# A change to a kernel

A Trainium2 kernel in raw Bass. Each change is traced through the code before it is run; then its result is given, and at the end why.

## The inputs

The reference program's inputs, by name, type and shape:

~~~text
x: float32 [6250, 128]
src: int32 [106250]
dst: int32 [106250]
edge_attr_128: float32 [106250, 128]
edge_weight: float32 [106250]
L0_gnn_W1: float32 [3, 128, 128]
L0_gnn_b1: float32 [3, 128]
L0_gnn_g1: float32 [3, 128]
L0_gnn_be1: float32 [3, 128]
L0_gnn_W2: float32 [3, 128, 128]
L0_gnn_b2: float32 [3, 128]
L0_gnn_gbn: float32 [2, 128]
L0_gnn_bbn: float32 [2, 128]
L1_gnn_W1: float32 [128, 128]
L1_gnn_b1: float32 [128]
L1_gnn_W2: float32 [128, 128]
L1_gnn_b2: float32 [128]
L2_gnn_W_l: float32 [128, 128]
L2_gnn_b_l: float32 [128]
L2_gnn_W_r: float32 [128, 128]
L2_gnn_gamma: float32 [128]
L2_gnn_beta: float32 [128]
L3_gnn_W_pool: float32 [128, 128]
L3_gnn_b_pool: float32 [128]
L3_gnn_W1_self: float32 [128, 128]
L3_gnn_W1_neigh: float32 [128, 128]
L3_gnn_b1: float32 [128]
L3_gnn_W2_self: float32 [128, 128]
L3_gnn_W2_neigh: float32 [128, 128]
L3_gnn_b2: float32 [128]
~~~

## The kernel

This version passes the check below. Parts that the changes do not touch are left out, as marked.

~~~python
import numpy as np
from contextlib import ExitStack
import concourse.bass as bass
from concourse import mybir
N = 6250
E = 106250
D = 128
GT = 8
G = 2 * -(-E // (2 * 128 * GT))
T = G * GT
EP = T * 128
GE = GT * 128
W = 128
NR = N + 150
BLK = 625
NBLK = N // BLK
TN = 125
TPB = BLK // TN
BIG = 3.0e38
CHUNK = -(-N // (G // 2))
# ... lines 21 to 23 left out
SUBJ = 5
NSUB = 10
NPAN = 4
HALF = 375
TW = SUBJ * BLK
# ... lines 29 to 37 left out
NTILE = N // TN
BPT = TN // ND
BPC = BLK // ND
HOTW = 256
HOT_SIZES = (4, 4, 4, 4, 4, 4, 1)
NHOT = len(HOT_SIZES)
# ... lines 44 to 55 left out
SHARES_TURN = SHARES_FROM + HL // GT
# ... lines 57 to 59 left out
def build_program(nc, a, out):
    F32, I32, BF16, U8 = mybir.dt.float32, mybir.dt.int32, mybir.dt.bfloat16, mybir.dt.uint8
    ALU, ACT, AX = mybir.AluOpType, mybir.ActivationFunctionType, mybir.AxisListType
    ctx = ExitStack()
    with ctx:
        def sb(name, shape, dt=F32):
            return ctx.enter_context(nc.sbuf_tensor(name, shape, dt))
        def sem(name):
            return ctx.enter_context(nc.semaphore(name))
        table = nc.dram_tensor("table", [NR, D], F32).ap()
        start_penalty = nc.dram_tensor("start_penalty", [G, GE], F32).ap()
        counts = nc.dram_tensor("counts", [NBLK, NSUB, 128, TW], U8).ap()
        turned = nc.dram_tensor("turned", [NBLK, 128, NBLK * TW], U8).ap()
# ... lines 73 to 75 left out
        degree_rows = nc.dram_tensor("degree_rows", [2, N], F32).ap()
        F32R = mybir.dt.float32r
        def sb_with(name, shape, also, dt=F32R):
            at = -(-nc.sbuf_base // 32) * 32
            tile = sb(name, *shape)
            return tile, nc.alloc_sbuf_tensor_at(also, [128, tile.shape[1] * 4 // 4], dt, offset=at)
        X, CX = sb_with("X", ([128, N],), "CX")
        HH_at = -(-nc.sbuf_base // 32) * 32
        HH, XH = sb_with("HH", ([128, 6400],), "XH")
        AA = sb("AA", [128, 6400])
        BB, CB = sb_with("BB", ([128, 6400],), "CB")
        H, A, B = HH[:, 0:N + W], AA[:, 0:N + W], BB[:, 0:N]
        DEG, XL = sb_with("DEG", ([128, 6400],), "XL")
        WS = H
        PAN = sb("PAN", [128, 6400])
        gbuf = [PAN[:, b * GT * D:(b + 1) * GT * D].rearrange("p (k f) -> p k f", k=GT) for b in range(2)]
        sel = [PAN[:, (2 + b) * GT * W:(3 + b) * GT * W].rearrange("p (k f) -> p k f", k=GT) for b in range(2)]
        panel = [PAN[:, 1600 * u:1600 * (u + 1)].bitcast(U8)[:, 0:TW] for u in range(NPAN)]
        x_at = HH_at - 4 * N - (-4 * N) % 32
        XR = nc.alloc_sbuf_tensor_at("XR", [128, NTILE * (3 * D + 1)], BF16, offset=x_at)
        x_wide = XR[:, :].rearrange("p (j w) -> p j w", w=3 * D + 1)
        x_parts = x_wide[:, :, 0:3 * D].rearrange("p j (q f) -> p j q f", q=3)
        tail = HH[:, 3376:6400]
        block_q, block_p = (tail[0:BPC, k * NBLK * WIN:(k + 1) * NBLK * WIN].rearrange("p (c e) -> p c e", c=NBLK)
                            for k in range(2))
        agg_rows = [tail[0:TN, 2 * NBLK * WIN + k * D:2 * NBLK * WIN + (k + 1) * D] for k in range(2)]
        win = [PAN[0:BPC, k * 2560:(k + 1) * 2560].bitcast(I32).rearrange("p (c e o) -> p c e o", c=NBLK, o=2)
# ... lines 103 to 111 stand in the diff
        hot = XP2F[:, :].bitcast(BF16).rearrange("p (r k w) -> p r k w", r=HOT_RING, k=4)
        halves = [w[:, :].rearrange("p (j f) -> p j f", f=D) for w in (XH, XL)]
        SSB = sb("SSB", [128, 2 * BLK])
        SS = [SSB[:, b * BLK:(b + 1) * BLK] for b in range(2)]
        ST = [sb(f"ST{b}", [128, TPB, D]) for b in range(2)]
        src_i = sb("src_i", [128, T + 2 * GT], I32)
        dst_f = sb("dst_f", [128, T])
        src_f = sb("src_f", [128, T + 2 * GT])
        flag_i = sb("flag_i", [1, 1], I32)
        keyloc = sb("keyloc", [128, T + GT])
        ew = sb("ew", [128, T + GT])
        is_end = sb("is_end", [128, T], BF16)
        idx_slot = [sb(f"idx_slot{b}", [128, GT], I32) for b in range(2)]
        col_slot = [sb(f"col_slot{b}", [128, GT]) for b in range(2)]
        ident = sb("ident", [128, 128])
        iota = sb("iota", [128, W])
        ones = sb("ones", [128, 128])
        base_i = sb("base_i", [1, G], I32)
        zneed_i = sb("zneed_i", [1, 1], I32)
# ... lines 131 to 138 left out
        rin = sb("rin", [128, N // TN])
        rdeg = sb("rdeg", [128, N // TN])
# ... lines 141 to 163 left out
        scan_rows = scan_rows_flat.rearrange("p (k f) -> p k f", k=GT)
        weighed = B[:, 5 * GE:6 * GE].rearrange("p (k e) -> p k e", k=GT)
        ahead = DEG[:, 0:N]
# ... lines 167 to 176 left out
        x_rows = BB[0:TN, :].rearrange("p (j f) -> p j f", f=D)
        pool_rows = [DEG[0:TN, b * TPB * D:(b + 1) * TPB * D].rearrange("p (j f) -> p j f", f=D) for b in range(2)]
        bias_end = SSB[0:TN, 3 * D:4 * D]
        end_rows_of = [BB[0:TN, d * TPB * D:(d + 1) * TPB * D].rearrange("p (j f) -> p j f", f=D) for d in range(NBLK)]
        lengths = SSB[:, 2 * D:2 * D + N // TN]
        tmp = [PAN[:, 3600 + j * T:3600 + (j + 1) * T] for j in range(3)]
        dst_i, next_i, next_f = tmp[0].bitcast(I32), tmp[1].bitcast(I32), tmp[2]
        least = B[:, 5888:5888 + G]
        far = PAN[0:G, 0:GE]
        dense_in = PAN[0:G, GE:2 * GE]
        beyond = PAN[0:1, 2 * GE:2 * GE + NBLK]
        zneed_f = PAN[0:1, 2 * GE + 16:2 * GE + 17]
# ... lines 189 to 193 left out
        near_w, near_k, same, before, behind = (BB[0:G, j * KRW:(j + 1) * KRW] for j in range(5))
        near_i = near_k.bitcast(I32)
        unit_w = SSB[0:G, 0:GE]
        sums_first = AA[0:TN, N:N + NBLK * TPB]
        sums_rest = SSB[0:TN, 0:(NBLK - 1) * NBLK * TPB].rearrange("p (c j) -> p c j", c=NBLK - 1)
# ... lines 199 to 204 left out
        wpanel = [w.rearrange("p (j d) -> p j d", j=SUBJ)
                  for w in (XP2F[:, :], PAN[:, 3200:6400])]
# ... lines 207 to 232 left out
        pool_ps = PS[:, 1024:1024 + TPB * 128]
        rev_ps = PS[:, 2048:3072]
        loaded_first = sem("loaded_first")
        loaded = sem("loaded")
        dve_chain = sem("dve_chain")
        const_ready = sem("const_ready")
        lohi_ps = sem("lohi_ps")
        lohi_done = sem("lohi_done")
        base_ps = sem("base_ps")
        flag_ps = sem("flag_ps")
        flag_ready = sem("flag_ready")
        general_slots = sem("general_slots")
        general_full = sem("general_full")
        general_used = sem("general_used")
        pen_out = sem("pen_out")
        place_chain = sem("place_chain")
        split_chain = sem("split_chain")
        xp_ready = sem("xp_ready")
        panel_in = [sem(f"panel_in{u}") for u in range(NPAN)]
# ... lines 252 to 258 stand in the diff
        first_at = sem("first_at")
        win_first = [sem(f"win_first{k}") for k in range(2)]
        win_rest = [sem(f"win_rest{k}") for k in range(2)]
        keys_made = sem("keys_made")
        keys_full = sem("keys_full")
        keys_kept = sem("keys_kept")
        hot_ready = sem("hot_ready")
        hot_full = sem("hot_full")
        hot_kept = sem("hot_kept")
        turns_full = sem("turns_full")
        turns_kept = sem("turns_kept")
        agg_made = sem("agg_made")
        agg_kept = sem("agg_kept")
        agg_turned = sem("agg_turned")
        agg_cols = sem("agg_cols")
        tile_full = sem("tile_full")
        tile_kept = sem("tile_kept")
        spare_ready = sem("spare_ready")
        rin_ready = sem("rin_ready")
        rin_out = sem("rin_out")
# ... lines 279 to 374 left out
        def tiles(i, b, ahead=0):
            return bass.ds(i * (2 * GT) + (b + ahead) * GT, GT)
        def bc(col, n):
            return col.to_broadcast([128, n])
# ... lines 379 to 381 left out
        def pool_gather(pool, source):
            for g in range(G):
                if g > 1:
                    pool.wait_ge(rows_weighed, g - 1)
                for k in range(GT):
                    t = g * GT + k
# ... lines 388 to 398 left out
        def cast_slot(v):
            if v % NCAST == 2:
                return CP[0:TN, 0:TW]
            return (CB if v >= 3 * NBLK * NSUB else CX)[0:TN, (v % NCAST) * TW:(v % NCAST + 1) * TW]
        def cast_tile(v):
            return cast_slot(v).rearrange("p (j d) -> p j d", j=SUBJ)
        def cast_to(v):
            return cast_slot(v).rearrange("p (j t f) -> p j t f", j=SUBJ, t=TPB)
        def cast_source(v):
            n, u = 1 + v // (NBLK * NSUB), v % (NBLK * NSUB)
            if n == 3:
                return panel[u % NPAN][0:TN, :].rearrange("p (j t f) -> p j t f", j=SUBJ, t=TPB)
            return panel[u % NPAN][0:TN, :].rearrange("p (t j f) -> p j t f", j=SUBJ, t=TPB)
        def sums_at(c, s):
            return (sums_rest[:, c - 1, s * SUBJ:(s + 1) * SUBJ] if c else sums_first[:, s * SUBJ:(s + 1) * SUBJ])
        def cast_may_start(eng, v):
            n, u = 1 + v // (NBLK * NSUB), v % (NBLK * NSUB)
            eng.wait_ge(panel_in[u % NPAN], 16 * (NBLK * NSUB // NPAN * (n - 1) + u // NPAN + 1))
            if v >= NCAST:
                eng.wait_ge(panel_used, NPAN + NBLK * NSUB + v - NCAST + 1)
        def act_casts(act, n, c, subs):
            for s in subs:
# ... lines 421 to 424 left out
                if n == 2:
                    for j in range(SUBJ):
# ... lines 427 to 431 left out
        def dve_casts(dve, n, c, subs):
            for s in subs:
                if s not in ON_DVE:
                    continue
                v = ((n - 1) * NBLK + c) * NSUB + s
                cast_may_start(dve, v)
                nc.vector.tensor_copy(cast_to(v), cast_source(v)).then_inc(cast_dve, 1)
                if n == 2:
                    nc.vector.tensor_reduce(out=sums_at(c, s), in_=cast_source(v), axis=AX.XY, op=ALU.add
                                            ).then_inc(panel_summed, 1)
        def sp_cast_panels(sp, n):
            for u in range(NBLK * NSUB):
                v = (n - 1) * NBLK * NSUB + u
                last = v - NPAN
                if last < 0:
                    sp.wait_ge(panel_used, NBLK * NSUB + v + 1)
                elif last // (NBLK * NSUB) == 1 and last % NSUB in ON_DVE:
                    sp.wait_ge(panel_summed, cast_done(last)[1] - len(ON_DVE) * NBLK)
                else:
# ... lines 451 to 460 stand in the diff
            def turn_keys(c):
                pe.wait_ge(keys_made, 2 if c else 1)
                if c:
                    pe.wait_ge(keys_kept, c)
                nc.tensor.transpose(keys_ps[0], block_q[:, c, :], ident[0:BPC, 0:BPC])
                nc.tensor.transpose(keys_ps[1], block_p[:, c, :], ident[0:BPC, 0:BPC]).then_inc(keys_full, 1)
            def bundle(t, m):
                g = t * NHOT + m
                ring, to = hot_slot(t, m)
                pe.wait_ge(hot_ready, g + 1)
                if g > 1:
                    pe.wait_ge(hot_kept, g - 1)
                for k in range(HOT_SIZES[m]):
                    last = nc.tensor.matmul(to[:, k, 0:ND * NTILE], hot[:, ring, k, 0:TN],
                                            hot[:, ring, k, 128:128 + ND * NTILE], start=True, stop=True)
                last.then_inc(hot_full, 1)
            def sums_and_turns(t, s):
                if s == 0:
                    pe.wait_ge(hot_kept, NHOT * (t + 1))
# ... lines 480 to 484 left out
                if n > 1:
                    pe.wait_ge(turns_kept, n - 1)
                for k in range(SUBJ):
                    j = s * SUBJ + k
                    nc.tensor.matmul(agg_wide, count_tile[t % 2][:, j, :], x_wide[0:TN, j, :], start=(j == 0),
                                     stop=False)
                    last = nc.tensor.transpose(turn_ps[n % 2][0:TN, k, 0:TN], count_tile[t % 2][:, j, :],
# ... lines 492 to 505 left out
            def linear(t):
                pe.wait_ge(agg_cols, min(t + 2, NTILE))
# ... lines 508 to 513 left out
            for t in range(NTILE + 4):
# ... lines 515 to 517 left out
                for s in range(NSUB):
                    if t < NTILE and s in HOT_AT:
                        bundle(t, HOT_AT[s])
                    if 0 <= t - 1 < NTILE:
                        sums_and_turns(t - 1, s)
                    if s == 3 and 0 <= t - 2 < NTILE:
                        turn_rows(t - 2)
                    if s == 6 and 0 <= t - 3 < NTILE:
                        linear(t - 3)
            pe.wait_ge(tile_kept, NTILE)
            pe.sem_inc(lin_full, NBLK)
            pe.sem_inc(dense_full, NBLK)
        def own_columns(lo):
            return (lo, 1) if lo % 2 == 0 else (lo - 1, 0)
        def add_own_halves(to, tile):
            for t in range(TPB):
                h, lo = (0, t * TN) if t < 3 else (1, t * TN - HALF)
                at, first = own_columns(lo)
                for part in range(2):
                    last = nc.tensor.matmul(to[h][:, at:at + TN + 1], halves[part][0:TN, tile(t), :],
                                            ident_r[0:TN, first:first + TN + 1], start=False,
                                            stop=(part == 1 and t in (2, 4)))
            return last
        def pe_dense(pe, n, lin, terms, ready, taken=None, scales=False, own=True, between=None):
# ... lines 542 to 550 left out
            for c in range(NBLK):
# ... lines 552 to 556 left out
                for s in range(NSUB):
# ... lines 558 to 565 left out
                    for j in range(SUBJ):
                        for part in range(2):
                            for h, (lo, w) in enumerate(((0, HALF + 1), (HALF, BLK - HALF))):
                                last = nc.tensor.matmul(wide_ps[b][h][:, 0:w], halves[part][0:TN, s * SUBJ + j, :],
                                                        cast_tile(v)[:, j, lo:lo + w],
                                                        start=(s == 0 and j == 0 and part == 0),
                                                        stop=(not own and s == NSUB - 1 and j == SUBJ - 1
                                                              and part == 1))
# ... lines 574 to 588 left out
        def keep_dense(act, n, i, b):
            act.wait_ge(dense_full, NBLK * n + i * 2 + (b + 1))
            for h, (lo, w) in enumerate(((0, HALF), (HALF, BLK - HALF))):
                at = bass.ds(i * (2 * BLK) + (b * BLK + lo), w)
                last = nc.scalar.activation(A[:, at], dense_ps[b][h], ACT.Copy)
            last.then_inc(dense_taken, 1)
        slices, known_blank = [ZBUILT * ZPARTS], [ZBUILT]
        def blank_slices(act, n):
            while known_blank[0] < slices[0] // ZPARTS:
                act.wait_ge(blanked[known_blank[0]], 16 * ZPARTS)
                act.sem_inc(shares_blank, 1)
                known_blank[0] += 1
            for _ in range(n):
# ... lines 602 to 609 left out
        def spread_degrees(act, which, to, out_sem, spread_sem):
            row = degree_rows[which:which + 1, :]
            act.wait_ge(out_sem, 16)
            act.dma_start(to, bass.AP(row.tensor, row.offset, [[0, 128], [1, N]])).then_inc(spread_sem, 16)
        def act_dense(act, n):
            for c in range(NBLK):
# ... lines 616 to 626 left out
                if n == 2 and c == 0:
                    act.wait_ge(xp_ready, 3 * NBLK)
                    act.dma_start(BB[:, :], a["x_rows"]).then_inc(x_rows_in, 16)
            keep_dense(act, n, (NBLK - 1) // 2, (NBLK - 1) % 2)
            act_linear_chunk(act, 2 * n, NBLK - 1, ACT.Identity, f"L0_b1_{n}", A)
            act.sem_inc(lin_src, NBLK)
# ... lines 633 to 638 left out
                    act.wait_ge(xp_ready, NBLK * (m + 1) + c - 1)
                nc.scalar.activation(SS[c % 2][:, :], B[:, chunk_cols(c)], ACT.Relu, bias=cf[:, 4:5],
                                     scale=cf[:, 3:4]).then_inc(ss_ready, 1)
            act.wait_ge(bn_coef, 2 * m + 2)
            block(0)
            block(1)
            for c in range(NBLK):
                act_row(act, m, c // 2, c % 2)
                if c + 2 < NBLK:
                    block(c + 2)
                if 0 < c < NSUB - 1:
                    act_casts(act, m + 1, 0, (c + 1,))
        def act_build(act):
            def keep_keys(c):
                act.wait_ge(keys_full, c + 1)
                nc.scalar.activation(q_cols(c), keys_ps[0], ACT.Copy)
                nc.scalar.activation(p_cols(c), keys_ps[1], ACT.Copy).then_inc(keys_kept, 1)
            def keep_bundle(t, m):
                g = t * NHOT + m
# ... lines 658 to 664 stand in the diff
                    hot_slot(t, m)[1][:, 0:n, 0:ND * NTILE].rearrange("p k (j d) -> p k j d", d=ND), ACT.Copy
                ).then_inc(hot_kept, 1)
            def keep_turns(t, s):
                n = t * NSUB + s
# ... lines 669 to 675 stand in the diff
                nc.scalar.activation(A[:, t * TN:(t + 1) * TN], turned_ps, ACT.Copy).then_inc(agg_cols, 1)
            def keep_linear(t):
                act.wait_ge(tile_full, t + 1)
                nc.scalar.activation(A[:, t * TN:(t + 1) * TN], tile_ps, ACT.Identity, bias=vec["L0_b1_0"]
                                     ).then_inc(tile_kept, 1)
            keep_keys(0)
            act.wait_ge(loaded, 16 * 3)
            for t in range(NTILE + 4):
                if t == 2:
                    for c in range(1, NBLK):
                        keep_keys(c)
                for s in range(NSUB):
                    if t < NTILE and s in HOT_AT:
                        keep_bundle(t, HOT_AT[s])
                    if 0 <= t - 1 < NTILE:
                        keep_turns(t - 1, s)
                    if s == 4 and 0 <= t - 2 < NTILE:
                        keep_columns(t - 2)
                    if s == 8 and 0 <= t - 3 < NTILE:
                        keep_linear(t - 3)
            act.sem_inc(lin_src, NBLK)
            act.sem_inc(lin_taken, NBLK)
            act.sem_inc(dense_taken, NBLK)
            act.sem_inc(panel_used, NBLK * NSUB)
# ... lines 700 to 726 stand in the diff
        def pool_build(pool):
            pairs = a["pairs"].rearrange("o (e k) -> (o e) k", k=2)
            def window(k, c):
                nc.gpsimd.indirect_dma_start(
                    out=win_to[k][:, c, :], out_offset=None, in_=pairs,
                    in_offset=bass.IndirectOffsetOnAxis(ap=first_i[0:BPC, k, c:c + 1], axis=0)).then_inc(win_rest[k] if c else win_first[k], 16)
            def spare_places():
                nc.gpsimd.iota(lo_spare, pattern=[[128 * SPARE_GAP, T]], base=0, channel_multiplier=SPARE_GAP,
                               allow_small_or_imprecise_dtypes=True).then_inc(spare_ready, 1)
            pool.wait_ge(first_at, 1)
            window(0, 0)
            window(0, 1)
            pool.wait_ge(first_at, 2)
            window(1, 0)
            for c in range(2, NBLK):
                window(0, c)
# ... lines 743 to 761 stand in the diff
                if t:
                    store_turned(t - 1)
        def pool_shares(pool):
            need = pool.value_load(zneed_i[0:1, 0:1], min_val=1, max_val=NBLK)
            pool.wait_ge(share_ready, 1)
            pool.wait_ge(shares_blank, need)
            pool.value_load(zneed_i[0:1, 0:1], min_val=1, max_val=NBLK)
            begun = 0
            for half in range(2):
                if half:
                    for b in range(NLANE):
                        pool.wait_ge(shares_out[b], 16 * ((begun - b + NLANE - 1) // NLANE))
                    pool.wait_ge(shares_blank, NBLK)
                for r in range(LANE):
                    for q in range(NLANE):
                        t = half * HL + q * LANE + r
                        if q * LANE + r >= HL:
                            continue
                        if begun >= NLANE:
                            pool.wait_ge(shares_out[begun % NLANE], 16 * (begun // NLANE))
                        nc.gpsimd.indirect_dma_start(
                            out=shares_flat, out_offset=bass.IndirectOffsetOnAxis(ap=share_at[:, t:t + 1], axis=0),
                            in_=share[:, t:t + 1], in_offset=None).then_inc(shares_out[begun % NLANE], 16)
                        begun += 1
# ... lines 786 to 853 left out
        def split_high(dve, rows, at):
            return nc.vector.tensor_copy(halves[0][0:TN, at, :], rows)
        def split_low(dve, rows, at):
            nc.vector.tensor_tensor(out=halves[1][0:TN, at, :], in0=rows,
                                    in1=halves[0][0:TN, at, :].bitcast(F32), op=ALU.subtract).then_inc(xp_ready, 1)
        def dve_split_rows(dve, r):
            dve_casts(dve, r + 1, 0, (1,))
            for c in range(NBLK):
                dve.wait_ge(rows_staged, NBLK * r + c + 3)
                rows, at = ST[c % 2][0:TN, :, :], slice(c * TPB, (c + 1) * TPB)
                split_high(dve, rows, at).then_inc(split_chain, 1)
                dve.wait_ge(split_chain, NBLK * r + c + 1)
                split_low(dve, rows, at)
                if 2 <= c < NSUB - 1:
                    dve_casts(dve, r + 1, 0, (c + 1,))
        def dve_build(dve):
            x_rows = AA[0:TN, :].rearrange("p (j f) -> p j f", f=D)
            thr = first_f[0:BPC, 0, :]
            def split_x(s):
                rows = x_rows[:, s * SUBJ:(s + 1) * SUBJ, :]
                part = lambda q: x_parts[0:TN, s * SUBJ:(s + 1) * SUBJ, q, :]
                placed_after(dve, nc.vector.tensor_copy(part(0), rows))
                placed_after(dve, nc.vector.tensor_tensor(out=rows, in0=rows, in1=part(0), op=ALU.subtract))
                placed_after(dve, nc.vector.tensor_copy(part(1), rows))
                nc.vector.tensor_tensor(out=part(2), in0=rows, in1=part(1), op=ALU.subtract).then_inc(xp_ready, 1)
            def chosen(c0, c1):
                n = c1 - c0
                less = block_q[:, c0:c1, :]
                limit = thr[:, c0:c1].unsqueeze(2).to_broadcast([BPC, n, WIN])
# ... lines 883 to 887 left out
            def keys(c0, c1, temps):
                n = c1 - c0
                q, p = block_q[:, c0:c1, :], block_p[:, c0:c1, :]
                limit = thr[:, c0:c1].unsqueeze(2).to_broadcast([BPC, n, WIN])
# ... lines 892 to 898 left out
            def bundle(t, m):
                c, at = divmod(t * BPT + 4 * m, BPC)
                g = t * NHOT + m
# ... lines 902 to 904 left out
                for k in range(HOT_SIZES[m]):
                    nc.vector.tensor_scalar(hot[:, ring, k, 0:TN], iota_h[:, 0:TN], p_cols(c)[:, at + k:at + k + 1], None,
                                            ALU.is_equal)
                    last = nc.vector.tensor_scalar(hot[:, ring, k, 128:128 + ND * NTILE], iota_h[:, 0:ND * NTILE],
                                                   q_cols(c)[:, at + k:at + k + 1], None, ALU.is_equal)
# ... lines 910 to 923 left out
            for c in range(NBLK):
                placed_after(dve, nc.vector.scalar_tensor_tensor(
                    out=spare[0:BPC, :], in0=first_ps, scalar=thr[:, c:c + 1], in1=ones[0:BPC, 0:1].to_broadcast([BPC, T]),
# ... lines 927 to 941 left out
            first_temps = [PAN[0:BPC, 5120 + WIN * k:5120 + WIN * (k + 1)].unsqueeze(1) for k in range(2)]
            keys(0, 1, first_temps)
            chosen(1, NBLK)
            for s in range(3, 6):
                split_x(s)
            dve.wait_ge(keys_kept, 1)
            shares_made = [0]
            for t in range(NTILE + 4):
                for m in range(NHOT):
                    if t < NTILE:
                        if m == 0 and t % TPB == 0 and t:
                            dve.wait_ge(keys_kept, t // TPB + 1)
                        bundle(t, m)
                    if t == 0 and m < 4:
                        split_x(6 + m)
                    if t == 0 and m == 5:
                        more = [AA[0:BPC, lo:lo + (NBLK - 1) * WIN].rearrange("p (c e) -> p c e", e=WIN)
                                for lo in (3840, 4992)]
                        keys(1, NBLK, more)
                    if t == 2 and m == 6:
                        dve.wait_ge(halves_in, 16 * 3)
                        for h in range(2):
# ... lines 964 to 972 stand in the diff
                        dve_share_places(dve)
                        dve.wait_ge(half_chain, 2 * 7 + T // GT)
                        dve.sem_inc(share_ready, 1)
                if t >= 8 and (t - 8) % TPB == 0:
                    chunk_stats((t - 8) // TPB)
        def part(dve, g):
            h, q = divmod(g * GT, HL)
            if g:
                dve.wait_ge(half_chain, 2 * 7 + g)
            dve_share_columns(dve, h, q, GT).then_inc(half_chain, 1)
        def dve_unit_weights(dve):
            def step(n, ins):
                ins.then_inc(unit_chain, 1)
                dve.wait_ge(unit_chain, n)
            dve.wait_ge(near_in, 32)
            nc.vector.memset(same[:, 0:1], 0.0)
            step(1, nc.vector.tensor_tensor(out=same[:, 1:KRW], in0=near_i[:, 1:KRW], in1=near_i[:, 0:KRW - 1],
                                            op=ALU.is_equal))
            nc.vector.tensor_tensor_scan(before[:, 0:128 + GE], same[:, 0:128 + GE], near_w[:, 0:128 + GE],
# ... lines 992 to 1008 left out
        def dve_keep_units(dve):
            dve.wait_ge(unit_full, 1)
            for h in range(2):
                last = nc.vector.tensor_copy(ew[:, 0:T].rearrange("p (g k) -> p k g", k=GT)[:, 4 * h:4 * h + 4, :],
                                             unit_ps[h])
            last.then_inc(unit_kept, 1)
        def pe_units(pe):
            pe.wait_ge(unit_rows, 1)
            for k in range(GT):
                last = nc.tensor.transpose(unit_ps[k // 4][:, k % 4, :], unit_w[:, k * 128:(k + 1) * 128], ident[0:G, 0:G])
            last.then_inc(unit_full, 1)
        def dve_in_degrees(dve):
            dve.wait_ge(agg_kept, NTILE)
# ... lines 1022 to 1060 left out
        def dve_mean(dve):
            def mean(i, b):
                dve.wait_ge(panel_used, NPAN + NBLK * NSUB * 3 + i * (2 * NSUB) + (b + 1) * NSUB)
                for h, (lo, w) in enumerate(((0, HALF), (HALF, BLK - HALF))):
                    at = bass.ds(i * (2 * BLK) + (b * BLK + lo), w)
                    last = nc.vector.tensor_tensor(out=A[:, at], in0=A[:, at], in1=dense_ps[b][h], op=ALU.mult)
# ... lines 1067 to 1075 left out
        def dve_in_mean(dve):
            for c in range(NBLK):
# ... lines 1078 to 1081 left out
                dve.wait_ge(panel_used, NPAN + NBLK * NSUB * 4 + (c + 1) * NSUB)
# ... lines 1083 to 1087 left out
        def degree_mean(dve, c):
            for h, (lo, w) in enumerate(((0, HALF), (HALF, BLK - HALF))):
                at = slice(c * BLK + lo, c * BLK + lo + w)
                last = nc.vector.tensor_tensor(out=A[:, at], in0=A[:, at], in1=dense_ps[c % 2][h], op=ALU.mult)
# ... lines 1092 to 1103 left out
        def pe_chunk_linear(pe, lin, c, w, src, ps, own=None):
# ... lines 1105 to 1108 left out
            if own is not None:
                for part in range(2):
                    for t in range(TPB):
                        at, first = own_columns(t * TN)
                        end = min(at + TN + 1, 512)
                        rows = halves[part][0:TN, own * TPB + t, :]
                        last = nc.tensor.matmul(wide_ps[1][0][:, at:end], rows, ident_r[0:TN, first:first + end - at],
                                                start=False, stop=(part == 1 and t == TPB - 1))
                    nc.tensor.matmul(wide_ps[1][1][:, 0:BLK - 513], rows,
                                     ident_r[0:TN, first + end - at:first + TN - 1], start=False, stop=False)
                    last = nc.tensor.matmul(wide_ps[1][1][:, BLK - 513:BLK - 512], rows.bitcast(F32),
                                            ident[0:TN, TN - 1:TN], start=False, stop=part == 1)
# ... lines 1121 to 1154 left out
        def steps_between(pe, step, stage):
            def between(s):
                for k in range(6) if s == 0 else range(s + 5, min(s + 6, NBLK + 3)):
                    step(pe, k)
                if s == NSUB - 1:
                    if stage:
# ... lines 1161 to 1365 left out
        def act_scales(act):
            spread_degrees(act, 1, A[:, 0:N], rdeg_out, rdeg_spread)
# ... lines 1368 to 1372 left out
        def act_in_mean(act):
            spread_degrees(act, 0, A[:, 0:N], rin_out, rin_spread)
# ... lines 1375 to 1385 left out
        def pe_last(pe):
            def turn_messages(g):
                pe.wait_ge(rows_weighed, g + 1)
                pe.wait_ge(scanned, g + 2)
                for k in range(GT):
                    last = nc.tensor.transpose(msg_ps[:, k * 128:(k + 1) * 128], weighed[:, k, :], ident[:, :])
                last.then_inc(msg_full, 1)
            def turn_ends(g):
                pe.wait_ge(scanned, g + 3)
                pe.wait_ge(rev_kept, g + 1)
                for k in range(GT):
# ... lines 1397 to 1399 left out
            def sum_ends(g):
# ... lines 1401 to 1403 left out
                for k in range(GT):
                    last = nc.tensor.matmul(agg_ps[0], scan_rows[:, k, :], sel[0][:, k, :],
                                            start=(k == 0), stop=(k == GT - 1))
                last.then_inc(summed, 1)
            def part(u, h):
                c = u // NBLK
                lo, w = ((0, HALF), (HALF, BLK - HALF))[h]
                if h == 0:
                    pe.wait_ge(nodes_ready, nodes_done(c))
                    pe.wait_ge(wpanel_in[u % NWP], 16 * (u // NWP + 1))
                if u:
                    pe.wait_ge(part_taken, 2 * u - 1 + h)
                for j in range(SUBJ):
                    last = nc.tensor.matmul(part_ps[h], h_rows[0:TN, c * SUBJ + j, :], wpanel[u % NWP][0:TN, j, lo:lo + w],
                                            start=(j == 0), stop=(j == SUBJ - 1))
                last.then_inc(part_full, 1)
            def make_nodes(k):
# ... lines 1421 to 1427 left out
                for t in range(first, end):
                    to = ps[0:TN, (t - first) * 128:(t - first + 1) * 128]
                    at = slice((c * TPB + t) * TN, (c * TPB + t + 1) * TN)
                    nc.tensor.matmul(to, X[:, at], wt["L3_W1_self"], start=True, stop=False)
                    nc.tensor.matmul(to, A[:, at], wt["L3_W1_neigh"], start=False, stop=False)
# ... lines 1433 to 1442 left out
            def end(d):
# ... lines 1444 to 1447 left out
                for t in range(TPB):
                    at = slice((d * TPB + t) * TN, (d * TPB + t + 1) * TN)
                    part_of = slice(t * 128, (t + 1) * 128)
                    nc.tensor.matmul(msg_ps[0:TN, part_of], ahead[:, at], wt["L3_W2_neigh"], start=True, stop=True)
                    nc.tensor.matmul(rev_ps[0:TN, part_of], A[:, at], wt["L3_W2_self"], start=True, stop=True)
                    last = nc.tensor.transpose(end_ps[0:TN, part_of], X[:, at], ident[:, :])
# ... lines 1454 to 1459 left out
            for g in range(G):
                if g in PART_AT:
                    part(PART_AT[g], 0)
# ... lines 1463 to 1471 left out
                if g in PART_AT:
                    part(PART_AT[g], 1)
# ... lines 1474 to 1477 left out
            for u in range(PART_AT[G - 1] + 1, NBLK * (NBLK - 1)):
                for h in range(2):
                    part(u, h)
            turn_back(LAST)
            for d in range(NBLK):
                for h in range(2):
                    part(NBLK * (NBLK - 1) + d, h)
# ... lines 1485 to 1487 left out
        def act_last(act):
            def weigh_rows(g):
                act.wait_ge(msg_full, g + 2)
                act.wait_ge(gathered[g % 2], 16 * GT * (g // 2 + 1))
                for k in range(GT):
                    last = nc.scalar.activation(weighed[:, k, :], gbuf[g % 2][:, k, :], ACT.Copy,
                                                scale=ew[:, g * GT + k:g * GT + k + 1])
# ... lines 1495 to 1543 left out
        def dve_last(dve):
# ... lines 1545 to 1550 left out
            def select_ends(g):
                nc.vector.tensor_tensor(
                    out=sel[0][:, :, :], in0=iota[:, :].unsqueeze(1).to_broadcast([128, GT, W]),
                    in1=keyloc[:, g * GT:(g + 1) * GT].unsqueeze(2).to_broadcast([128, GT, W]),
                    op=ALU.is_equal).then_inc(sel_ready, 1)
            def place(g):
                base = dve.value_load(base_i[0:1, g:g + 1], min_val=0, max_val=N)
# ... lines 1558 to 1561 left out
            def take_part(u, h):
                lo, w = ((0, HALF), (HALF, BLK - HALF))[h]
                at = ahead[:, (u % NBLK) * BLK + lo:(u % NBLK) * BLK + lo + w]
                dve.wait_ge(part_full, 2 * u + h + 1)
                if u < NBLK:
                    nc.vector.tensor_copy(at, part_ps[h]).then_inc(part_taken, 1)
                else:
                    dve.wait_ge(part_taken, 2 * (u - NBLK) + h + 1)
                    nc.vector.tensor_tensor(out=at, in0=at, in1=part_ps[h], op=ALU.add).then_inc(part_taken, 1)
# ... lines 1571 to 1583 left out
            def end_sum(d):
# ... lines 1585 to 1591 left out
                nc.vector.tensor_tensor(out=rows, in0=rows, in1=bias_end.unsqueeze(1).to_broadcast([TN, TPB, D]),
# ... lines 1593 to 1647 left out
        def sp_last(sp):
            def penalties(g):
                sp.wait_ge(scanned, g + 1)
                sp.dma_start(pen[g % 2], start_penalty[g:g + 1, :].to_broadcast([128, GE])).then_inc(pen_in[g % 2], 16)
            def load_wpanel(u):
# ... lines 1653 to 1655 left out
                sp.dma_start(wpanel[u % NWP].rearrange("p j d -> p (j d)"),
                             piece(shares, d)[:, c * SUBJ * CJ:(c + 1) * SUBJ * CJ]).then_inc(wpanel_in[u % NWP], 16)
# ... lines 1658 to 1677 left out
        def invert(dve, array, floor, n, i=None):
            part = array[:, 0:N] if i is None else array[:, bass.ds(i * CHUNK, CHUNK)]
            ins = nc.vector.tensor_scalar(part, part, floor, None, ALU.max)
# ... lines 1681 to 1686 left out
            nc.vector.reciprocal(part, part)
# ... lines 1688 to 1726 left out
        def act_linear_rows(act, n, r, func, bias):
# ... lines 1728 to 1732 left out
            act.sem_inc(lin_taken, NBLK)
# ... lines 1734 to 1803 left out
        def dve_rownorm(dve, k, r, term, after, twice=False, by_length=False, pieces=None):
# ... lines 1805 to 1911 left out
        def dve_times(dve, dst, other, op, tell, after=None):
# ... lines 1913 to 1948 left out
        def dve_general(dve, n, keys, index, scale=None, extra=None, extra_cols=None, maximum=False,
                        start=None):
            nc.vector.memset(A[:, N if start is A else 0:N + W], -BIG if maximum else 0.0)
            if start is not None and start is not A:
                dve.drain()
                nc.vector.tensor_copy(A[:, 0:N], start[:, 0:N])
# ... lines 1955 to 1957 left out
            with dve.Fori(0, T // 2) as i:
                for b in range(2):
# ... lines 1960 to 1967 left out
                    with dve.Fori(0, 128) as e:
                        key = dve.value_load(keys[0:1, bass.ds(i * 256 + e + b * 128, 1)], min_val=0, max_val=N)
# ... lines 1970 to 1976 left out
                    dve.sem_inc(general_used, 1)
# ... lines 1978 to 1993 left out
        def _(sp):
# ... lines 1995 to 1997 left out
            def late_loads():
# ... lines 1999 to 2002 left out
                sp.dma_start(table[N:NR, :].rearrange("(p r) f -> p (r f)", p=75),
                             SSB[0:75, 0:2 * D]).then_inc(pen_out, 16)
            def usual(sp):
                sp_build(sp, late_loads)
                for b in range(2):
                    sp.sem_inc(rows_out[b], 16 * (NBLK // 2) * 5)
                for u in range(2):
                    sp.wait_ge(tile_out[u], 16 * NTILE // 2)
                    sp.wait_ge(turned_out[u], 16 * NTILE // 2)
# ... lines 2012 to 2025 left out
        def _(pool):
# ... lines 2027 to 2061 left out
        def _(act):
# ... lines 2063 to 2117 left out
        def _(dve):
            link(dve, nc.vector.memset(tick[:, 2:4], 0.0))
            for c in (summed, placed, msg_full, scanned, lin_taken, rows_full, rows_staged, ss_kept, back_full,
                      sd_ready, scaled, yT_kept, dense_taken):
                dve.sem_inc(c, 2)
            dve.sem_inc(rev_kept, 1)
            dve.sem_inc(panel_used, NPAN)
            nc.vector.memset(SSB[:, :], 0.0)
            nc.vector.memset(ones_h[:, :], 1.0)
            nc.vector.memset(DEG[:, N:N + W], 1.0)
# ... lines 2128 to 2136 left out
            link(dve, nc.vector.tensor_reduce(out=least, in_=dst_f[:, :].rearrange("p (g k) -> p g k", k=GT),
                                              axis=AX.X, op=ALU.min))
            link(dve, nc.vector.tensor_reduce(out=most, in_=dst_f[:, :].rearrange("p (g k) -> p g k", k=GT),
                                              axis=AX.X, op=ALU.max))
            dve.sem_inc(lohi_done, 1)
# ... lines 2142 to 2146 left out
            dve.sem_inc(lohi_done, 1)
# ... lines 2148 to 2156 left out
            link(dve, nc.vector.scalar_tensor_tensor(out=dense_in, in0=row_h[:, 256:256 + GE], scalar=float(N),
                                                     in1=dense_in, op0=ALU.is_lt, op1=ALU.mult))
            link(dve, nc.vector.tensor_tensor(out=far, in0=far, in1=dense_in, op=ALU.max))
            link(dve, nc.vector.scalar_tensor_tensor(out=far, in0=row_i, scalar=float(N), in1=far,
# ... lines 2161 to 2164 left out
            dve.sem_inc(lohi_done, 1)
# ... lines 2166 to 2181 left out
            dve.sem_inc(flag_ready, 1)
            load_flag(dve)
            link(dve, nc.vector.tensor_copy(base_i[:, :], PS[0:1, 512:512 + G]))
            link(dve, nc.vector.tensor_tensor(
                out=beyond, in0=PS[0:1, 512 + G + G // 2 - 1:512 + G + G // 2].to_broadcast([1, NBLK]),
# ... lines 2187 to 2189 left out
            link(dve, nc.vector.tensor_tensor(
                out=keyloc[:, 0:T].rearrange("p (g k) -> p g k", k=GT),
                in0=dst_f[:, :].rearrange("p (g k) -> p g k", k=GT),
                in1=PS[:, 512:512 + G].unsqueeze(2).to_broadcast([128, G, GT]), op=ALU.subtract))
            def first_general():
# ... lines 2195 to 2198 left out
                dve.sem_inc(lin_src, NBLK)
# ... lines 2200 to 2223 left out
            def general_rest():
# ... lines 2225 to 2229 left out
                dve.sem_inc(lin_src, NBLK)
# ... lines 2231 to 2236 left out
                dve.sem_inc(lin_src, NBLK)
# ... lines 2238 to 2248 left out
                dve.sem_inc(yT_kept, NBLK)
# ... lines 2250 to 2262 left out
                nc.vector.tensor_tensor(out=A[:, 0:N], in0=A[:, 0:N], in1=WS[:, 0:N], op=ALU.mult)
# ... lines 2264 to 2269 left out
        def _(pe):
# ... lines 2271 to 2278 left out
            nc.tensor.matmul(PS[:, 512:512 + G], lohi[0:G, 0:1].to_broadcast([G, 128]), ident[0:G, 0:G],
                             start=True, stop=True)
            nc.tensor.matmul(PS[:, 512 + G:512 + 2 * G], lohi[0:G, 1:2].to_broadcast([G, 128]), ident[0:G, 0:G],
# ... lines 2282 to 2340 left out
VECTORS = {
    **{f"L0_{v}_{m}": (f"L0_gnn_{v}", m) for v in ("b1", "g1", "be1", "b2") for m in range(3)},
    **{f"L0_{v}_{m}": (f"L0_gnn_{v}", m) for v in ("gbn", "bbn") for m in range(2)},
# ... lines 2344 to 2347 left out
def kernel(**inputs):
# ... lines 2349 to 2354 left out
    def by_partition(x):
        rows = np.zeros((128, N // TN, D), x.dtype)
        rows[:TN] = x.reshape(N // TN, TN, D).transpose(1, 0, 2)
# ... lines 2358 to 2367 left out
    padded = np.full(EP + 2, N, dst.dtype)
# ... lines 2369 to 2371 left out
    arrays = {
# ... lines 2373 to 2375 left out
        "src_t": edges(np.asarray(inputs["src"]), T + 2 * GT, 0),
        "pairs": np.ascontiguousarray(np.stack([
            np.concatenate([padded[1:-1], np.full(2 * WIN, N, dst.dtype)]),
            np.concatenate([np.asarray(inputs["src"]), np.zeros(EP + 2 * WIN - E, dst.dtype)])], axis=1)).reshape(1, -1),
        "src_flat": edges(np.asarray(inputs["src"]), T, N).T.reshape(1, EP).copy(),
        "dst_flat": padded[1:-1].reshape(1, EP).copy(),
        "ew_rows": with_edges(edges(np.asarray(inputs["edge_weight"]), T, 0).T.reshape(-1), 0, 0),
        "ew_t": edges(np.asarray(inputs["edge_weight"]), T + GT, 0),
        "dst_t": edges(padded[1:-1], T, N),
        "dst_next_t": edges(padded[2:], T, N),
        "dst_half": in_halves(padded[1:-1], -1, N),
        "src_half": in_halves(edges(np.asarray(inputs["src"]), T, 0).T.reshape(-1), 0, 0),
        "ew_half": in_halves(edges(np.asarray(inputs["edge_weight"]), T, 0).T.reshape(-1), 0, 0),
        "dst_rows": with_edges(padded[1:-1], -1, N),
# ... lines 2390 to 2397 left out
    out = nc.dram_tensor("out", (N, D), mybir.dt.float32, kind="ExternalOutput").ap()
    build_program(nc, handles, out)
    return run_bass_kernel_spmd(nc, [{f"in_{n}": v for n, v in arrays.items()}], core_ids=[0]).results[0]["out"]
~~~

## The check

Each version is built for the chip and then run in the instruction-level simulator with its race detector on. The run must end, and the outputs must be finite and agree with the reference within bounds. A version can fail by a data race, a semaphore race, a deadlock, NaN or inf, wrong values, a read of memory that it has not written, or a refusal by the build. The simulator fills memory that was never written with NaN and refuses most reads of bytes that still belong to an earlier tile.

## Change 1, to the kernel above

~~~diff
--- before.py
+++ after.py
@@ -103,9 +103,10 @@
                for k in range(2)]
         win_to = [PAN[0:BPC, k * 2560:(k + 1) * 2560].bitcast(I32).rearrange("p (c e) -> p c e", c=NBLK)
                   for k in range(2)]
-        count_tile = [w.rearrange("p (j d) -> p j d", d=TN) for w in
-                      (BB[0:TN, 0:TW].bitcast(BF16), BB[0:TN, 3200:3200 + TW].bitcast(BF16))]
-        bytes_of = [PAN[0:TN, 1600 * u:1600 * (u + 1)].bitcast(U8)[:, 0:N].rearrange("p (s f) -> p s f", s=NBLK)
+        tile_of = [BB[:, 3200 * u:3200 * u + TW].bitcast(BF16) for u in range(2)]
+        count_tile = [w[0:TN, :].rearrange("p (j d) -> p j d", d=TN) for w in tile_of]
+        whole_tile = [w.rearrange("p (s f) -> p s f", s=NSUB) for w in tile_of]
+        bytes_of = [PAN[:, 1600 * u:1600 * (u + 1)].bitcast(U8)[:, 0:N].rearrange("p (s f) -> p s f", s=NBLK)
                     for u in range(4)]
         stage, count_bytes = bytes_of[0:2], bytes_of[2:4]
         XP2F, CP = sb_with("XP2", ([128, 3200],), "CP")
@@ -252,7 +253,8 @@
         panel_used = sem("panel_used")
         panel_summed = sem("panel_summed")
         turned_out = [sem(f"turned_out{u}") for u in range(2)]
-        bytes_made = sem("bytes_made")
+        bytes_turn = sem("bytes_turn")
+        rows_blank = sem("rows_blank")
         tile_out = [sem(f"tile_out{u}") for u in range(2)]
         first_row = sem("first_row")
         x_in = sem("x_in")
@@ -451,10 +453,10 @@
                     sp.wait_ge(*cast_done(last))
                 c, s = divmod(u, NSUB)
                 if n == 3:
-                    sp.dma_start(panel[u % NPAN][0:TN, :], turned[c, 0:TN, s * TW:(s + 1) * TW]
+                    sp.dma_start(panel[u % NPAN], turned[c, :, s * TW:(s + 1) * TW]
                                  ).then_inc(panel_in[u % NPAN], 16)
                 else:
-                    sp.dma_start(panel[u % NPAN][0:TN, :], counts[c, s, 0:TN, :]).then_inc(panel_in[u % NPAN], 16)
+                    sp.dma_start(panel[u % NPAN], counts[c, s, :, :]).then_inc(panel_in[u % NPAN], 16)
         def hot_slot(t, m):
             return (t * NHOT + m) % HOT_RING, hot_ps[(t * NHOT + m) % 2]
         def pe_build(pe):
@@ -658,7 +660,7 @@
                 act.wait_ge(hot_full, g + 1)
                 if m == 0 and t > 1:
                     act.wait_ge(agg_made, t - 1)
-                    act.wait_ge(bytes_made, t - 1)
+                    act.wait_ge(tile_out[t % 2], 16 * (t // 2))
                 n, first = HOT_SIZES[m], 4 * m
                 nc.scalar.activation(
                     count_tile[t % 2].rearrange("p j (k d) -> p k j d", d=ND)[:, first:first + n, :, :],
@@ -669,7 +671,7 @@
                 act.wait_ge(turns_full, n + 1)
                 if s == 0 and t > 1:
                     act.wait_ge(turned_out[t % 2], 16 * (t // 2))
-                nc.scalar.activation(stage[t % 2][:, s, :].rearrange("p (k n) -> p k n", k=SUBJ),
+                nc.scalar.activation(stage[t % 2][0:TN, s, :].rearrange("p (k n) -> p k n", k=SUBJ),
                                      turn_ps[n % 2][0:TN, :, 0:TN], ACT.Copy).then_inc(turns_kept, 1)
             def keep_columns(t):
                 act.wait_ge(agg_turned, t + 1)
@@ -700,27 +702,31 @@
         def act_build_rest(act):
             act.wait_ge(blank_built, 16 * ZBUILT * 10)
             act.wait_ge(blank_out, 16)
-            act.wait_ge(bytes_made, NTILE)
+            for u in range(2):
+                act.wait_ge(tile_out[u], 16 * NTILE // 2)
             act.sem_inc(shares_blank, ZBUILT)
         def sp_build(sp, late_loads):
             late_loads()
             sp.dma_start(blank.rearrange("p (m f) -> p m f", m=8),
                          SSB[:, 0:800].unsqueeze(1).to_broadcast([128, 8, 800])).then_inc(blank_out, 16)
             zeros = SSB[:, 0:800].unsqueeze(1).to_broadcast([128, 4, 800])
+            sp.dma_start(PAN[TN:128, 0:3600].rearrange("p (m f) -> p m f", m=9),
+                         SSB[TN:128, 0:400].unsqueeze(1).to_broadcast([128 - TN, 9, 400])).then_inc(rows_blank, 16)
+            sp.dma_start(PAN[TN:128, 6096:6400], SSB[TN:128, 0:304]).then_inc(rows_blank, 16)
+            sp.dma_start(BB[TN:128, 0:5600].rearrange("p (m f) -> p m f", m=7),
+                         SSB[TN:128, 0:800].unsqueeze(1).to_broadcast([128 - TN, 7, 800])).then_inc(rows_blank, 16)
+            sp.dma_start(BB[TN:128, 5600:5888], SSB[TN:128, 0:288]).then_inc(rows_blank, 16)
+            sp.dma_start(BB[TN:128, 6096:6400], SSB[TN:128, 0:304]).then_inc(rows_blank, 16)
             def blank_part(c, r):
                 sp.dma_start(piece(shares, c)[:, r * 3200:(r + 1) * 3200].rearrange("p (m f) -> p m f", m=4),
                              zeros).then_inc(blank_built, 16)
-            def store_tile(t):
-                sp.wait_ge(bytes_made, t + 1)
-                at = t % TPB * BLK
-                sp.dma_start(counts[t // TPB, :, 0:TN, at:at + BLK].rearrange("s p f -> p s f"),
-                             count_bytes[t % 2]).then_inc(tile_out[t % 2], 16)
             sp.wait_ge(pen_out, 32)
             for dst, src in ((half_dst, a["dst_half"]), (half_src, a["src_half"]), (half_w, a["ew_half"])):
                 sp.dma_start(dst, src).then_inc(halves_in, 16)
             blanks = 0
+            sp.wait_ge(rows_blank, 80)
             for t in range(NTILE):
-                store_tile(t)
+                sp.wait_ge(hot_kept, NHOT * (t + 1))
                 while blanks < min(10 * ZBUILT, (t + 1) * 10 * ZBUILT // NTILE):
                     blank_part(*divmod(blanks, 10))
                     blanks += 1
@@ -743,19 +749,20 @@
             pool.wait_ge(first_at, 3)
             for c in range(1, NBLK):
                 window(1, c)
-            def make_bytes(t):
+            def store_tile(t):
                 pool.wait_ge(hot_kept, NHOT * (t + 1))
-                if t > 1:
-                    pool.wait_ge(tile_out[t % 2], 16 * (t // 2))
-                nc.gpsimd.tensor_copy(count_bytes[t % 2].rearrange("p s f -> p (s f)"),
-                                      count_tile[t % 2].rearrange("p j d -> p (j d)")).then_inc(bytes_made, 1)
+                pool.wait_ge(bytes_turn, t + 1)
+                at = t % TPB * BLK
+                pool.dma_start(counts[t // TPB, :, :, at:at + BLK].rearrange("s p f -> p s f"), whole_tile[t % 2]
+                               ).then_inc(tile_out[t % 2], 16)
             def store_turned(t):
                 pool.wait_ge(turns_kept, NSUB * (t + 1))
-                pool.dma_start(turned[:, 0:TN, t * BLK:(t + 1) * BLK].rearrange("s p f -> p s f"), stage[t % 2]
+                pool.dma_start(turned[:, :, t * BLK:(t + 1) * BLK].rearrange("s p f -> p s f"), stage[t % 2]
                                ).then_inc(turned_out[t % 2], 16)
+            pool.wait_ge(rows_blank, 80)
             for t in range(NTILE + 1):
                 if t < NTILE:
-                    make_bytes(t)
+                    store_tile(t)
                 if t == 3:
                     pool.wait_ge(keys_kept, NBLK)
                     spare_places()
@@ -964,9 +971,12 @@
                             dve_half_weights(dve, h)
                     if m == 2 and 0 <= t - 2 < NTILE:
                         keep_rows(t - 2)
-                    if m in ((4, 6) if t % 4 else (1, 4, 6)) and 3 <= t < NTILE and shares_made[0] < T // GT:
-                        part(dve, shares_made[0])
-                        shares_made[0] += 1
+                    if m == 2 and 1 <= t <= NTILE:
+                        dve.sem_inc(bytes_turn, 1)
+                        for _ in range(2 if t % 4 else 3):
+                            if 3 <= t < NTILE and shares_made[0] < T // GT:
+                                part(dve, shares_made[0])
+                                shares_made[0] += 1
                     if t == NTILE and m == 3:
                         dve.wait_ge(hot_full, NHOT * NTILE)
                         dve.wait_ge(spare_ready, 1)
~~~

### Trace

1. Hunks in order.
- a. `tile_of`: `BB` columns 0:3125 and 3200:6325, all 128 partitions, bf16. `whole_tile` is [128, 10, 625]. `bytes_of` (`stage`, `count_bytes`) grows from 125 to 128 partitions of `PAN`.
- b. `bytes_made` goes; `bytes_turn` and `rows_blank` come.
- c. `sp_cast_panels` loads 128 partitions of `counts` and `turned` into `panel`.
- d. `keep_bundle` waits on `tile_out[t % 2]` in place of `bytes_made`.
- e. `keep_turns` writes `stage[..][0:TN]`.
- f. `act_build_rest` waits on both `tile_out`.
- g. `sp_build`: five zeroing DMAs into partitions 125:128 of `PAN` and `BB`, a wait `rows_blank >= 80`; SP's `store_tile` is replaced by a wait on `hot_kept`.
- h. `pool_build`: `make_bytes` is replaced by a casting DMA `whole_tile` to `counts`; `turned` is stored with 128 partitions.
- i. `dve_build`: `bytes_turn` incremented at m == 2; `part` calls gathered there.

2. Constants. G = 2 * ceil(106250 / 2048) = 104, T = 832, GE = 1024, TW = 3125, NTILE = 50, NBLK = 10, NHOT = 7, T // GT = 104.

3. Is the new store legal? `whole_tile` holds 6250 bf16 = 10 x 625; the destination `counts[t // TPB, :, :, at:at + BLK]` is [128, 10, 625] uint8. The Trainium skill's "DMA: Bandwidth & Descriptors" ties a cast during DMA to GpSimd, and `pool.dma_start` issues it. Descriptors: 128 x 10 = 1280 runs, the same shape as `store_turned`. In the zeroing DMAs 3600 = 9 x 400 and 5600 = 7 x 800; the repeats are on the source side, which is allowed.

4. Do rows 125:128 hold written bytes before the 128-row stores read them?
- `whole_tile[0]` reads `BB` 0:3125, zeroed by the 0:5600 DMA.
- `whole_tile[1]` reads 3200:6325. Zeroed: 3200:5888 and 6096:6400. The gap 5888:6096 is 208 = 2G columns. `least = B[:, 5888:5888 + G]` fills 5888:5992 on all 128 partitions. The definition of `most` is left out; 5992:6096 is its width.
- `stage[0]` is 6250 bytes from `PAN` word 0, to word 1562; `stage[1]` words 1600 to 3162. Both lie inside the zeroed 0:3600.
- The gap in `PAN`, 3600:6096, equals `tmp` (3 x 832 = 2496), so the zeroing avoids it.
Pool waits `rows_blank >= 80` (5 x 16, only the full count is awaited) before either store. `cast_source` reads `panel[..][0:TN]`, so the extra rows never enter a result.

5. Is `least` on rows 125:128 ordered before the store reads it? DVE writes it under `link` at the start, long before `bundle`; `hot_ready` leads through `hot_full` to `hot_kept`, which `store_tile` awaits. That chain covers it.

6. Do the zeroing DMAs collide with earlier users of those rows? `far`, `dense_in` and `near_*` use `[0:G]`, partitions 0 to 103. `win` uses `[0:BPC]`; `ND` is left out, but BPT = 25 bundles columns per tile gives ND = 5, BPC = 125, so rows 0:125. No overlap on 125:128. The source `SSB` is read by the `blank` DMA printed just above with the same position on SP, after `late_loads`; the wait that follows DVE's `memset(SSB)` lies in lines left out. `half_dst`, `lo_spare` and `share` are defined in lines left out, so their overlap with these rows cannot be formed.

7. Slot reuse of `count_tile`. `keep_bundle(t, 0)` for t = 2 waits `tile_out[0] >= 16`, t = 3 `tile_out[1] >= 16`, t = 49 `tile_out[1] >= 384`. Store t - 2 is the (t // 2)-th on its semaphore. One store per semaphore is in flight, since store t needs `hot_kept >= 7(t + 1)`, which follows ACT's wait. Final totals 25 x 16 = 400 = `16 * NTILE // 2`. The overwrite is guarded.

8. `bytes_turn`. DVE increments at m == 2 for t = 1 to 50: fifty increments. `store_tile(t)` needs t + 1, given at trip t + 1; t = 49 needs 50, given at t = 50. The count is met.

9. Does the new wait close a cycle? Store t needs DVE at (t + 1, m = 2), after `bundle(t + 1, 0..2)` and `keep_rows(t - 1)`. The waits inside `bundle` and `keep_rows` are left out; by the ring they need PE's `hot_full` a few bundles back and `agg_made` for tile t - 1. PE's `bundle(t + 1, m)` needs `hot_kept >= g - 1`, and `keep_bundle(t + 1, 0)` needs store t - 1, which needs DVE at (t, 2), earlier. PE issues `sums_and_turns(t - 1)` in trip t, which needs `keep_turns`, whose s == 0 wait is `turned_out` for tile t - 3. Pool's order is store_tile(t), then store_turned(t - 1). store_turned(t - 3) sits behind store_tile(t - 2), needing DVE at (t - 1, 2). Every dependency points backwards.

10. The side waits. Pool at t == 3 waits `keys_kept >= 10`; ACT runs `keep_keys(1..9)` at the head of trip 2, needing `keys_made >= 2` from DVE at (0, 5), after the windows issued before Pool's loop. ACT's trip 2 precedes any `tile_out` wait. DVE at (2, 6) waits `halves_in`; SP issues those loads after `pen_out`, before `rows_blank`. In the build loop SP's `hot_kept` wait blocks only `blank_part`.

11. `part` calls. For t = 3 to 49: 47 trips, 12 with t % 4 == 0. New: 35 x 2 + 12 x 3 = 106, capped at 104. Old: the same 106. `part(g)` waits `half_chain >= 14 + g`; the fourteen come from `dve_half_weights` at (2, 6), before (3, 2). The final wait `2 * 7 + T // GT` = 118 is reached. Consecutive `part` calls are each separated by that wait.

12. Waits that went with removed blocks. `make_bytes` waited `tile_out` for `count_bytes`, now unused. `act_build_rest` waited `bytes_made >= 50`, meaning `count_tile` was free; it now waits for the stores themselves, a later point. SP's old `store_tile` implied `hot_kept`; the new line keeps it. `usual` still waits `tile_out` and `turned_out` at 400 before the panel loads read `counts` and `turned`, which are now written on all 128 rows: 5 tiles x 625 = 3125 per block, 50 x 625 = `NBLK * TW`.

13. Panel loads now write rows 125:128 of `PAN` up to word 5581, over `tmp` rows. They start after `panel_used` and the store waits, when the build is over; the last readers of `tmp` are in lines left out.

14. Weighing. No printed line shows a certain fault. Counts, cycles and shapes close. The riskiest new access is the read of `BB` rows 125:128 by `store_tile`, closed by `pool.wait_ge(rows_blank, 80)` and by `least` filling part of the gap. Possible faults remain in unseen lines: `most`'s place, tensors sharing those three rows with the zeroing DMAs (a race), and the bf16 to uint8 cast of leftover words. The forecast is a pass.

Verdict before the run: it passes the check (chance of passing: 66 in 100).

### Result

The version passed the check. It also gave the right result on a Trainium2 chip.

## Why change 1 passed

A near version read memory that it had not written, or went out of bounds:

~~~text
RuntimeError: Attempt to read data for sbuf tensor PAN (id: 15) accessed memory that's partially uninitialized
~~~

From that version to this one (the hunks that bear on the fault; 3 others are left out):

~~~diff
--- before.py
+++ after.py
@@ -104,6 +104,7 @@
         win_to = [PAN[0:BPC, k * 2560:(k + 1) * 2560].bitcast(I32).rearrange("p (c e) -> p c e", c=NBLK)
                   for k in range(2)]
-        count_tile = [w.rearrange("p (j d) -> p j d", d=TN) for w in
-                      (BB[0:TN, 0:TW].bitcast(BF16), BB[0:TN, 3200:3200 + TW].bitcast(BF16))]
+        tile_of = [BB[:, 3200 * u:3200 * u + TW].bitcast(BF16) for u in range(2)]
+        count_tile = [w[0:TN, :].rearrange("p (j d) -> p j d", d=TN) for w in tile_of]
+        whole_tile = [w.rearrange("p (s f) -> p s f", s=NSUB) for w in tile_of]
         bytes_of = [PAN[:, 1600 * u:1600 * (u + 1)].bitcast(U8)[:, 0:N].rearrange("p (s f) -> p s f", s=NBLK)
                     for u in range(4)]
@@ -709,25 +711,21 @@
                          SSB[:, 0:800].unsqueeze(1).to_broadcast([128, 8, 800])).then_inc(blank_out, 16)
             zeros = SSB[:, 0:800].unsqueeze(1).to_broadcast([128, 4, 800])
+            sp.dma_start(PAN[TN:128, 0:3600].rearrange("p (m f) -> p m f", m=9),
+                         SSB[TN:128, 0:400].unsqueeze(1).to_broadcast([128 - TN, 9, 400])).then_inc(rows_blank, 16)
+            sp.dma_start(PAN[TN:128, 6096:6400], SSB[TN:128, 0:304]).then_inc(rows_blank, 16)
+            sp.dma_start(BB[TN:128, 0:5600].rearrange("p (m f) -> p m f", m=7),
+                         SSB[TN:128, 0:800].unsqueeze(1).to_broadcast([128 - TN, 7, 800])).then_inc(rows_blank, 16)
+            sp.dma_start(BB[TN:128, 5600:5888], SSB[TN:128, 0:288]).then_inc(rows_blank, 16)
+            sp.dma_start(BB[TN:128, 6096:6400], SSB[TN:128, 0:304]).then_inc(rows_blank, 16)
             def blank_part(c, r):
                 sp.dma_start(piece(shares, c)[:, r * 3200:(r + 1) * 3200].rearrange("p (m f) -> p m f", m=4),
                              zeros).then_inc(blank_built, 16)
-            def store_tile(t):
-                sp.wait_ge(bytes_made, t + 1)
-                at = t % TPB * BLK
-                sp.dma_start(counts[t // TPB, :, :, at:at + BLK].rearrange("s p f -> p s f"),
-                             count_bytes[t % 2]).then_inc(tile_out[t % 2], 16)
-            def store_turned(t):
-                sp.wait_ge(turns_kept, NSUB * (t + 1))
-                sp.dma_start(turned[:, :, t * BLK:(t + 1) * BLK].rearrange("s p f -> p s f"), stage[t % 2]
-                             ).then_inc(turned_out[t % 2], 16)
             sp.wait_ge(pen_out, 32)
             for dst, src in ((half_dst, a["dst_half"]), (half_src, a["src_half"]), (half_w, a["ew_half"])):
                 sp.dma_start(dst, src).then_inc(halves_in, 16)
             blanks = 0
-            for t in range(NTILE + 1):
-                if t:
-                    store_turned(t - 1)
-                if t < NTILE:
-                    store_tile(t)
+            sp.wait_ge(rows_blank, 80)
+            for t in range(NTILE):
+                sp.wait_ge(hot_kept, NHOT * (t + 1))
                 while blanks < min(10 * ZBUILT, (t + 1) * 10 * ZBUILT // NTILE):
                     blank_part(*divmod(blanks, 10))
@@ -752,16 +750,23 @@
             for c in range(1, NBLK):
                 window(1, c)
-            def make_bytes(t):
+            def store_tile(t):
                 pool.wait_ge(hot_kept, NHOT * (t + 1))
                 pool.wait_ge(bytes_turn, t + 1)
-                if t > 1:
-                    pool.wait_ge(tile_out[t % 2], 16 * (t // 2))
-                nc.gpsimd.tensor_copy(count_bytes[t % 2][0:TN, :, :].rearrange("p s f -> p (s f)"),
-                                      count_tile[t % 2].rearrange("p j d -> p (j d)")).then_inc(bytes_made, 1)
-            for t in range(NTILE):
-                make_bytes(t)
+                at = t % TPB * BLK
+                pool.dma_start(counts[t // TPB, :, :, at:at + BLK].rearrange("s p f -> p s f"), whole_tile[t % 2]
+                               ).then_inc(tile_out[t % 2], 16)
+            def store_turned(t):
+                pool.wait_ge(turns_kept, NSUB * (t + 1))
+                pool.dma_start(turned[:, :, t * BLK:(t + 1) * BLK].rearrange("s p f -> p s f"), stage[t % 2]
+                               ).then_inc(turned_out[t % 2], 16)
+            pool.wait_ge(rows_blank, 80)
+            for t in range(NTILE + 1):
+                if t < NTILE:
+                    store_tile(t)
                 if t == 3:
                     pool.wait_ge(keys_kept, NBLK)
                     spare_places()
+                if t:
+                    store_turned(t - 1)
         def pool_shares(pool):
             need = pool.value_load(zneed_i[0:1, 0:1], min_val=1, max_val=NBLK)
~~~

The change widens the stores to `counts` and `turned` from 125 to 128 partitions, while ACT fills `stage` and `count_tile` only on `[0:TN]`. Partitions 125:128 are where it could break. The check's rule decides: a DMA source is a read, and such a read of bytes never written fails.

The near version had the widening without the blanking. SP's `store_tile` read `count_bytes[t % 2]` whole, though `tensor_copy` wrote only `count_bytes[t % 2][0:TN, :, :]`; `store_turned` read `stage[t % 2]` whole. Both lie in `PAN`, hence "PAN (id: 15) accessed memory that's partially uninitialized". The message names no instruction. The likely first read is `count_bytes[0]` (words 3200 to 4762), since that loop issues `store_tile(0)` before `store_turned(0)`.

This version stops reading `count_bytes`. It zeroes `PAN[TN:128, 0:3600]`, which covers `stage` (words 0 to 1562, 1600 to 3162), and zeroes `BB[TN:128]` except columns 5888:6096. `least` fills 5888:5992; the other 104 columns likely hold `most`, whose definition is left out. `pool.wait_ge(rows_blank, 80)` (five DMAs of 16) precedes both stores. The starting kernel was protected by `0:TN` on both sides of each store. Those rows reach no result, because `cast_source` reads `[0:TN, :]`. The chip run was right; no chip run of the near version is shown.

The trace in hindsight. Step 4 decided it: it matched each 128-row read to a zeroing DMA and to `rows_blank >= 80`, and the gap in `BB` to `least` and, unseen, `most`.

Step 10 is false as worded at "ACT's trip 2 precedes any `tile_out` wait": `keep_bundle(2, 0)` makes that wait inside trip 2, and only the `keep_keys` calls at its head come before it, which is enough for the conclusion.

Step 13 is true but loose at "up to word 5581, over `tmp` rows". Panels 2 and 3 cover words 3200 to 3981 and 4800 to 5581, so of `tmp` (3600:6096) words 3982 to 4799 and 5582 to 6095 are untouched; the bound is right, the cover partial. Step 14 names `BB` as riskiest; the near run failed on `PAN`.

Steps 4 (`most`), 6 (`ND`, `SSB` wait, `half_dst`), 9 (DVE's waits), 11 (fourteen `half_chain` increments) and 13 rested on left-out lines. The pass settles the gap columns and the race on rows 125:128; the chip run shows the cast harmless for these inputs.

To carry over. When a DMA out of SBUF is widened to 128 partitions while its producers write only `[0:TN]`, list the columns it reads on the extra rows, match each range to a writer, and find the full-count wait before the first store.
